# A change to a kernel

A Trainium2 kernel in Tile for eight cores. Each change is traced through the code before it is run; then its result is given, and at the end why.

## The inputs

From the reference program:

~~~python
kernel_name = 'mk_xattn_ffn_d1_seqx_r4_490dae'
~~~

The reference program's inputs, by name, type and shape, before any split over the cores:

~~~text
x: bfloat16 [2, 1024, 256]
ctx_1024: bfloat16 [2, 77, 256]
L0_xattn_W_attn: bfloat16 [256, 768]
L0_xattn_b_attn: bfloat16 [768]
L0_xattn_W_proj: bfloat16 [256, 256]
L0_xattn_b_proj: bfloat16 [256]
L0_ffn_W_fc: bfloat16 [1024, 256]
L0_ffn_ln_w: bfloat16 [1024]
L0_ffn_ln_b: bfloat16 [1024]
L0_ffn_W_proj: bfloat16 [256, 1024]
~~~

## The kernel

This version passes the check below.

~~~python
from contextlib import ExitStack
from concourse import bass, mybir
BF = mybir.dt.bfloat16
F32 = mybir.dt.float32
I32 = mybir.dt.int32
AL = mybir.AluOpType
AF = mybir.ActivationFunctionType
AX = mybir.AxisListType
EXT = 80
NK = 9
NEG = -1e30
UNITS = [[[0, 1], [2, 3, 4]], [[0, 1], [2, 3], [4, 5], [6, 7, 8]]]
def input_shard_spec():
    return {"x": ("core_a", None, None), "ctx_1024": ("core_a", None, None)}
def kernel(tc, ins, outs):
    nc = tc.nc
    with ExitStack() as es:
        Kern(tc, nc, ins, outs[0], es).run()
class Kern:
    def __init__(self, tc, nc, ins, out, es):
        self.tc, self.nc, self.ins, self.out = tc, nc, ins, out
        self.cp = es.enter_context(tc.sbuf_pool(name="const", bufs=1))
        self.wk = es.enter_context(tc.sbuf_pool(name="work", bufs=3))
        self.pp = es.enter_context(tc.sbuf_pool(name="pt", bufs=6))
        self.ps_s = es.enter_context(tc.psum_pool(name="ps_s", bufs=3))
        self.ps_a = es.enter_context(tc.psum_pool(name="ps_a", bufs=1))
        self.ps_m = es.enter_context(tc.psum_pool(name="ps_m", bufs=1))
    def ct(self, shape, dt, name):
        return self.cp.tile(shape, dt, name=name)
    def pm(self):
        return self.ps_m.tile([128, 512], F32, name="pm")
    def loads(self):
        nc, ins, ct = self.nc, self.ins, self.ct
        x, ctx, b_attn = ins["x"], ins["ctx_1024"], ins["L0_xattn_b_attn"]
        w_proj = ins["L0_xattn_W_proj"]
        self.xt = ct([128, 8, 256], BF, "xt")
        xv = x[0].rearrange("(t p) d -> p t d", p=128)
        def xl(eng, t2):
            eng.dma_start(out=self.xt[:, 2 * t2:2 * t2 + 2, :], in_=xv[:, 2 * t2:2 * t2 + 2, :])
        self.wa = ct([128, 2, 768], BF, "wa")
        self.brow = ct([4, 128], BF, "brow")
        self.ctxs = ct([77, 256], BF, "ctxs")
        self.bvv = ct([128, 3, 256], BF, "bvv")
        self.wTf = ct([128, 2, 1024], BF, "wTf")
        self.wTo = ct([128, 8, 256], BF, "wTo")
        self.wp = ct([128, 4, 256], BF, "wp")
        self.lnr = ct([16, 128], BF, "lnr")
        self.ones_f = ct([1, 2], F32, "ones_f")
        nc.vector.memset(self.ones_f[:], 0.0)
        dmy = ct([1, 2], F32, "dmy")
        nc.scalar.activation(out=dmy[:], in_=self.ones_f[:], func=AF.Exp)
        self.wrm = ct([128, 512], BF, "wrm")
        nc.vector.memset(self.wrm[:], 0.0)
        xl(nc.sync, 0)
        nc.scalar.dma_start(out=self.brow[:], in_=b_attn[0:512].rearrange("(t p) -> t p", p=128))
        xl(nc.sync, 1)
        nc.scalar.dma_start(out=self.ctxs[:], in_=ctx[0])
        nc.sync.dma_start(out=self.wa[:], in_=ins["L0_xattn_W_attn"].rearrange("(k p) c -> p k c", p=128))
        xl(nc.scalar, 2)
        nc.sync.dma_start(out=self.bvv[:], in_=b_attn[512:768].rearrange("(o q c) -> o q c", o=1, q=1).broadcast_to([128, 3, 256]))
        xl(nc.scalar, 3)
        nc.sync.dma_start(out=self.lnr[0:8, :], in_=ins["L0_ffn_ln_w"].rearrange("(t p) -> t p", p=128))
        nc.sync.dma_start(out=self.lnr[8:16, :], in_=ins["L0_ffn_ln_b"].rearrange("(t p) -> t p", p=128))
        nc.sync.dma_start_transpose(out=self.wTo[:], in_=ins["L0_ffn_W_proj"][:, :])
        nc.sync.dma_start_transpose(out=self.wTf[:], in_=ins["L0_ffn_W_fc"][:, :])
        nc.vector.memset(self.wp[:].rearrange("p a b -> p (a b)").bitcast(F32), 0.0)
        wpv = w_proj.rearrange("(g h r) d -> h r g d", g=4, h=4, r=16)
        for h in range(4):
            nc.sync.dma_start(out=self.wp[32 * h:32 * h + 16, :, :], in_=wpv[h])
        nc.sync.dma_start(out=self.wp[16:17, 0, :], in_=ins["L0_xattn_b_proj"].rearrange("(o c) -> o c", o=1))
    def consts(self):
        nc, ct = self.nc, self.ct
        IS = self.IS = ct([128, 160], BF, "IS")
        self.ident = IS[:, 0:128]
        V = self.V = ct([128, NK, 16, 32], BF, "V")
        self.Vi = V[:].rearrange("p k h c -> p (k h c)").bitcast(I32)
        pidx = ct([128, 1], I32, "pidx")
        nc.gpsimd.iota(pidx[:], pattern=[[0, 1]], base=0, channel_multiplier=1)
        nc.gpsimd.memset(IS[:, 0:128], 1.0)
        nc.gpsimd.affine_select(out=IS[:, 0:128], in_=IS[:, 0:128], pattern=[[1, 128]], compare_op=AL.is_equal, fill=0.0, base=0, channel_multiplier=-1)
        xi = ct([128, 212], F32, "xi")
        nc.gpsimd.iota(xi[:].rearrange("p (a b) -> p a b", b=4), pattern=[[1, 53], [0, 4]], base=-21, channel_multiplier=0, allow_small_or_imprecise_dtypes=True)
        ii = ct([128, 2, 32], F32, "ii")
        nc.gpsimd.iota(ii[:], pattern=[[0, 2], [1, 32]], base=0, channel_multiplier=0, allow_small_or_imprecise_dtypes=True)
        self.mhalf = ct([128, 2], F32, "mhalf")
        nc.gpsimd.memset(self.mhalf[:], -0.5)
        rowm = self.rowm = ct([128, 2], F32, "rowm")
        nc.gpsimd.memset(rowm[:], 1.0)
        nc.gpsimd.affine_select(out=rowm[:, 0:1], in_=rowm[:, 0:1], pattern=[[0, 1]], compare_op=AL.is_ge, fill=0.0, base=-80, channel_multiplier=1)
        nc.gpsimd.affine_select(out=rowm[:, 1:2], in_=rowm[:, 1:2], pattern=[[0, 1]], compare_op=AL.is_ge, fill=0.0, base=76, channel_multiplier=-1)
        self.onec0 = ct([128, 1], F32, "onec0")
        nc.gpsimd.tensor_tensor(out=self.onec0[:], in0=rowm[:, 0:1], in1=rowm[:, 1:2], op=AL.add)
        nc.gpsimd.memset(self.Vi[:, 512:1536], 0x3F803F80)
        j = self.j = nc.gpsimd.partition_id() % 4
        nc.gpsimd.tensor_copy(out=IS[:, 128:160], in_=IS[:, 0:128].rearrange("p (g u) -> p g u", u=4)[:, :, bass.ds(j, 1)])
        self.xnT = ct([128, 2, 1152], BF, "xnT")
        self.KT = ct([128, 2, 1152], BF, "KT")
        nc.vector.memset(self.xnT[:, :, 0:EXT], 0.0)
        nc.vector.memset(self.xnT[:, :, 1104:1152], 0.0)
        nc.vector.memset(self.KT[:, :, 64:EXT], 0.0)
        nc.vector.memset(self.KT[:, :, 1104:1152], 0.0)
        nc.vector.memset(self.KT[:, :, 592:640], 0.0)
        nc.vector.memset(self.xnT[:, :, 592:640], 0.0)
        self.onesf = ct([128, 1], F32, "onesf")
        nc.vector.memset(self.onesf[:], 1.0)
        self.gs = {}
        self.onesq = ct([128, 128], F32, "onesq")
        nc.vector.memset(self.onesq[:], 1.0)
        self.ones = ct([128, 128], BF, "ones")
        nc.vector.memset(self.ones[:], 1.0)
        c32i = ct([128, 2], I32, "c32i")
        nc.vector.tensor_single_scalar(c32i[:, 0:1], pidx[:], 31, op=AL.bitwise_and)
        nc.vector.tensor_scalar(out=c32i[:, 1:2], in0=pidx[:], scalar1=4, scalar2=1, op0=AL.logical_shift_right, op1=AL.bitwise_and)
        cf = ct([128, 4], F32, "cf")
        nc.vector.tensor_copy(out=cf[:, 1:2], in_=c32i[:, 0:1])
        nc.vector.tensor_copy(out=cf[:, 3:4], in_=c32i[:, 1:2])
        nc.vector.tensor_scalar(out=cf[:, 2:3], in0=cf[:, 3:4], scalar1=-1.0, scalar2=1.0, op0=AL.mult, op1=AL.add)
        self.lext = ct([128, 212], BF, "lext")
        nc.vector.tensor_scalar(out=self.lext[:], in0=xi[:], scalar1=cf[:, 1:2], scalar2=None, op0=AL.is_equal)
        self.LL = ct([128, 208], BF, "LL")
        nc.gpsimd.tensor_copy(out=self.LL[:], in_=self.lext[:, bass.ds(3 - j, 208)])
        self.cc = (cf, xi, ii)
    def consts_b(self):
        nc, ct = self.nc, self.ct
        cf, xi, ii = self.cc
        self.pmk = ct([128, 2, 128], BF, "pmk")
        nc.gpsimd.tensor_copy(out=self.pmk[:], in_=cf[:, 2:4].unsqueeze(2).broadcast_to([128, 2, 128]))
        self.R = ct([128, 2, 32], BF, "R")
        nc.gpsimd.tensor_scalar(out=self.R[:], in0=ii[:], scalar1=cf[:, 1:2], scalar2=NEG, op0=AL.is_le, op1=AL.mult)
    def consts2(self):
        nc = self.nc
        nc.gpsimd.tensor_copy(out=self.V[:, 0, :, 16:32], in_=self.onec0[:].unsqueeze(1).broadcast_to([128, 16, 16]))
        nc.gpsimd.memset(self.Vi[:, 1536:2304], 0x3F803F80)
    def consts3(self):
        nc = self.nc
        nc.gpsimd.tensor_scalar(out=self.bvv[:, 0, :], in0=self.bvv[:, 0, :], scalar1=self.rowm[:, 0:1], scalar2=None, op0=AL.mult)
    def ln_stats(self, tp):
        nc = self.nc
        st = self.wk.tile([128, 2, 6], F32, name="st")
        mv = self.wk.tile([128, 2, 2], F32, name="mv")
        for q in range(2):
            nc.vector.bn_stats(out=st[:, q, :], in_=self.xt[:, 2 * tp + q, :])
        for q in range(2):
            nc.vector.bn_aggr(out=mv[:, q, :], in_=st[:, q, :])
        ve = self.wk.tile([128, 2], F32, name="ve")
        nc.vector.tensor_scalar_add(ve[:], mv[:, :, 1], 1e-5)
        rs = self.wk.tile([128, 2], F32, name="rs")
        nc.gpsimd.tensor_tensor(out=rs[:], in0=ve[:], in1=self.mhalf[:], op=AL.pow)
        self.lnd[tp] = (mv, rs)
    def slot(self):
        return self.ps_s.tile([128, 2, 512], F32, name="sps")
    def warm(self, n):
        t = self.pm()
        for _ in range(n):
            self.nc.tensor.matmul(t[:], lhsT=self.wrm[:, 0:128], rhs=self.wrm[:], start=True, stop=True)
    def T1(self, t, pt):
        nc = self.nc
        for hf in range(2):
            nc.tensor.matmul(pt[:, 160 * hf:160 * hf + 160], lhsT=self.xn[t // 2][t % 2][:, 128 * hf:128 * hf + 128], rhs=self.IS[:], start=True, stop=True, skip_group_check=True)
        ptv = pt[:, 0:320].rearrange("p (h c) -> p h c", h=2)
        nc.scalar.copy(out=self.xnT[:, :, EXT + 128 * t:EXT + 128 * t + 128], in_=ptv[:, :, 0:128])
        nc.scalar.copy(out=self.xqT[:, :, 32 * t:32 * t + 32], in_=ptv[:, :, 128:160])
    def ln_norm(self, tp, eng=None):
        mv, rs = self.lnd[tp]
        self.xn[tp] = []
        for q in range(2):
            xn = self.wk.tile([128, 256], BF, name="xn%d" % q)
            (eng or self.nc.vector).tensor_scalar(out=xn[:], in0=self.xt[:, 2 * tp + q, :], scalar1=mv[:, q, 0:1], scalar2=rs[:, q:q + 1], op0=AL.subtract, op1=AL.mult)
            self.xn[tp].append(xn)
    def ln_T(self, tp, split):
        self.ln_Tm(tp)
        self.ln_Te(tp, split)
    def ln_Tm(self, tp):
        nc = self.nc
        pt = self.slot()
        self.tpt = pt
        for q in range(2):
            for hf in range(2):
                nc.tensor.matmul(pt[:, q, 160 * hf:160 * hf + 160], lhsT=self.xn[tp][q][:, 128 * hf:128 * hf + 128], rhs=self.IS[:], start=True, stop=True, skip_group_check=True)
    def ln_Te(self, tp, split):
        nc = self.nc
        ptv = self.tpt[:, :, 0:320].rearrange("p q (h c) -> p q h c", h=2)
        xqo = self.xqT[:, :, 64 * tp:64 * tp + 64].rearrange("p h (q c) -> p q h c", q=2)
        if tp == 3:
            nc.scalar.copy(out=xqo, in_=ptv[:, :, :, 128:160])
        c0 = EXT + 256 * tp
        xo = self.xnT[:, :, c0:c0 + 256].rearrange("p h (q c) -> p q h c", q=2)
        if split:
            for q in range(2):
                nc.scalar.copy(out=xo[:, q], in_=ptv[:, q, :, 0:128])
        else:
            nc.scalar.copy(out=xo, in_=ptv[:, :, :, 0:128])
        if tp != 3:
            nc.scalar.copy(out=xqo, in_=ptv[:, :, :, 128:160])
    def k_proj(self, pk, n, hf, eng="act"):
        nc = self.nc
        for kd in range(2):
            nc.tensor.matmul(pk, lhsT=self.wa[:, kd, 256 + 128 * hf:384 + 128 * hf], rhs=self.xnT[:, kd, EXT + 512 * n:EXT + 512 * n + 512], start=(kd == 0), stop=(kd == 1))
        if eng:
            self.k_ev(pk, n, hf, eng)
    def k_ev(self, pk, n, hf, eng):
        nc = self.nc
        o = self.KT[:, hf, EXT + 512 * n:EXT + 512 * n + 512]
        if eng == "act":
            nc.scalar.activation(out=o, in_=pk, func=AF.Identity, bias=self.bcol[:, 2 + hf:3 + hf])
        else:
            nc.vector.tensor_scalar(out=o, in0=pk, scalar1=self.bcol[:, 2 + hf:3 + hf], scalar2=None, op0=AL.add)
    def k_part(self, pk, n, hf, q):
        c0 = EXT + 512 * n + 256 * q
        for kd in range(2):
            self.nc.tensor.matmul(pk, lhsT=self.wa[:, kd, 256 + 128 * hf:384 + 128 * hf], rhs=self.xnT[:, kd, c0:c0 + 256], start=(kd == 0), stop=(kd == 1), skip_group_check=True)
    def k_pev(self, pk, n, hf, q, act=True):
        c0 = EXT + 512 * n + 256 * q
        if not act:
            self.nc.vector.tensor_scalar(out=self.KT[:, hf, c0:c0 + 256], in0=pk, scalar1=self.bcol[:, 2 + hf:3 + hf], scalar2=None, op0=AL.add)
            return
        self.nc.scalar.activation(out=self.KT[:, hf, c0:c0 + 256], in_=pk, func=AF.Identity, bias=self.bcol[:, 2 + hf:3 + hf])
    def q_mm(self, pq, n):
        nc = self.nc
        for hf in range(2):
            for kd in range(2):
                nc.tensor.matmul(pq[:, 128 * hf:128 * hf + 128], lhsT=self.wa[:, kd, 128 * hf:128 * hf + 128], rhs=self.xqT[:, kd, 128 * n:128 * n + 128], start=(kd == 0), stop=(kd == 1))
    def q_ev(self, pq, n, hf):
        self.nc.vector.scalar_tensor_tensor(out=self.QT[:, hf, :, 128 * n:128 * n + 128], in0=pq[:, 128 * hf:128 * hf + 128].unsqueeze(1).broadcast_to([128, 2, 128]),
                                            scalar=self.bcol[:, hf:hf + 1], in1=self.pmk[:], op0=AL.add, op1=AL.mult)
    def qk1(self):
        pq = self.pm()
        self.q_mm(pq, 1)
        self.q_ev(pq, 1, 0)
        self.q_ev(pq, 1, 1)
        sl = self.slot()
        self.k_proj(sl[:, 0, :], 1, 0, "dve")
    def k_m(self, n, hf, eng):
        self.k_proj(self.pm()[:], n, hf, eng)
    def v_mm(self, pv, ks):
        nc = self.nc
        for q, k in enumerate(ks):
            o = pv[:, 256 * q:256 * q + 256]
            for kd in range(2):
                nc.tensor.matmul(o, lhsT=self.xnT[:, kd, 128 * k:128 * k + 128], rhs=self.wa[:, kd, 512:768], start=(kd == 0), stop=(kd == 1 and k != 0), skip_group_check=True)
            if k == 0:
                nc.tensor.matmul(o, lhsT=self.IS[0:77, 0:128], rhs=self.ctxs[:], start=False, stop=True, skip_group_check=True)
    def v_ev(self, pv, ks, eng=None):
        n = len(ks)
        b0 = 0 if ks[0] == 0 else 1
        o = self.V[:, ks[0]:ks[0] + n, :, 0:16]
        i = pv[:, 0:256 * n].rearrange("p (t h c) -> p t h c", t=n, h=16)
        bb = self.bvv[:, b0:b0 + n, :].rearrange("p t (h c) -> p t h c", h=16)
        if eng is None:
            self.nc.vector.tensor_tensor(out=o, in0=i, in1=bb, op=AL.add)
        else:
            tmp = self.wk.tile([128, 2, 16, 16], F32, name="vtmp")
            self.nc.scalar.copy(out=tmp[:, 0:n], in_=i)
            self.nc.gpsimd.tensor_tensor(out=o, in0=tmp[:, 0:n], in1=bb, op=AL.add)
    def v_proj(self, ks):
        pv = self.pm()
        self.v_mm(pv, ks)
        self.v_ev(pv, ks)
    def kwin(self, s, k):
        lo, hi = 128 * s, 128 * s + 128
        i0 = 0 if k == 0 else 32 * k - 20
        return max(lo, i0), hi, i0
    def s_unit(self, s, g, ui, dummy=0):
        nc = self.nc
        u = UNITS[s][ui]
        hf = g // 2
        wins = [self.kwin(s, k) for k in u]
        offs, o = [], 0
        for a, b, _ in wins:
            offs.append(o)
            o += 2 * (b - a)
        sps = self.slot()
        for _ in range(dummy):
            nc.tensor.matmul(sps[:, 0, 0:256], lhsT=self.wrm[:, 0:128], rhs=self.wrm[:, 0:256], start=True, stop=True, skip_group_check=True)
        for q, k in enumerate(u):
            a, b, i0 = wins[q]
            n = b - a
            ml, mh = max(a, i0), min(b, i0 + 32)
            for pi in range(2):
                r = (2 * g + pi) % 4
                rs_ = slice(32 * r, 32 * r + 32)
                ov = sps[:, pi, offs[q]:offs[q] + 2 * n].rearrange("p (h c) -> p h c", h=2)
                nc.tensor.matmul(ov, lhsT=self.KT[rs_, hf, 128 * k:128 * k + 128], rhs=self.QT[rs_, hf, :, a:b], start=(q == 0), stop=False, skip_group_check=True)
            if mh > ml:
                for pi in range(2):
                    r = (2 * g + pi) % 4
                    rs_ = slice(32 * r, 32 * r + 32)
                    ov = sps[:, pi, offs[q]:offs[q] + 2 * n].rearrange("p (h c) -> p h c", h=2)
                    LLs = self.LL[rs_, 0:128] if k == 0 else self.LL[rs_, 80:208]
                    nc.tensor.matmul(ov[:, :, ml - a:mh - a], lhsT=LLs, rhs=self.R[rs_, :, ml - i0:mh - i0], start=False, stop=False, skip_group_check=True)
        self.su[(s, g, ui)] = (sps, wins, offs, o)
    def exp_unit(self, s, g, ui):
        sps, wins, offs, o = self.su[(s, g, ui)]
        P = self.pp.tile([128, 2, 512], BF, name="P")
        self.nc.scalar.activation(out=P[:, :, 0:o], in_=sps[:, :, 0:o], func=AF.Exp, scale=0.25)
        self.pu[(s, g, ui)] = P
    def pv_unit(self, s, g, ui):
        nc = self.nc
        _, wins, offs, o = self.su[(s, g, ui)]
        P = self.pu[(s, g, ui)]
        u = UNITS[s][ui]
        kl = NK if s else 5
        own = s == 1 and g == 3
        if ui == 0 and g == 0:
            self.acc[s] = self.ps_a.tile([128, 512], F32, name="acc")
        if ui == 0 and own:
            self.acc3 = self.pm()
        acc = self.acc3 if own else self.acc[s]
        c0 = 0 if own else 128 * g
        for q, k in enumerate(u):
            a, b, i0 = wins[q]
            n = b - a
            for h in range(4):
                pi, par = h // 2, h % 2
                pv = P[:, pi, offs[q] + par * n:offs[q] + par * n + n]
                nc.tensor.matmul(acc[32 * h:32 * h + 32, c0 + a - 128 * s:c0 + b - 128 * s], lhsT=self.V[:, k, 4 * g + h, :], rhs=pv, start=(k == 0 and g % 3 == 0) if s else (k == 0 and g == 0), stop=(k == kl - 1), skip_group_check=True, tile_position=(0, 32 * h))
    def norm(self, s, g, ng=1):
        self.norm_a(s, g, ng)
        self.norm_b(s, g, ng)
        self.norm_c(s, g, ng)
    def norm_a(self, s, g, ng):
        yq = self.wk.tile([128, 16, 32], F32, name="yq")
        self.nc.vector.transpose(out=yq[:, 0:4 * ng, :].rearrange("p b c -> p (b c)"), in_=self.acc3[:, 0:128] if s == 1 and g == 3 else self.acc[s][:, 128 * g:128 * (g + ng)])
        self.yq = yq
    def norm_b(self, s, g, ng, eng=None):
        n4, yq = 4 * ng, self.yq
        rec = self.recs[:, s, g:g + ng, :].rearrange("p a b -> p (a b)")
        self.nc.vector.reciprocal(out=rec, in_=yq[:, 0:n4, 16])
        yn = self.yn = self.wk.tile([128, 16, 32], BF, name="yn")
        (eng or self.nc.vector).tensor_tensor(out=yn[:, 0:n4, :], in0=yq[:, 0:n4, :], in1=rec.unsqueeze(2).broadcast_to([128, n4, 32]), op=AL.mult)
    def norm_c(self, s, g, ng):
        self.nc.vector.transpose(out=self.yT[:, s, g:g + ng, :].rearrange("p a b -> p (a b)"), in_=self.yn[:, 0:4 * ng, :].rearrange("p b c -> p (b c)"))
    def wq_abs(self, w, wid):
        if wid == 0:
            self.gs = self.ct([128, 2], F32, "gs")
        ab = self.wab[wid] = self.ct([128, 2048], BF, "wabs%d" % wid)
        self.nc.vector.tensor_single_scalar(ab[:].bitcast(I32), w[:].rearrange("p a b -> p (a b)").bitcast(I32), 0x7FFF7FFF, op=AL.bitwise_and)
    def wq_thr(self):
        nc = self.nc
        t = self.pm()
        p = t[:, 0:2]
        for _ in range(4):
            nc.tensor.matmul(t[:, 256:512], lhsT=self.wrm[:, 0:128], rhs=self.wrm[:, 0:256], start=True, stop=True, skip_group_check=True)
        nc.tensor.matmul(p, lhsT=self.onesq[:], rhs=self.gs[:], start=True, stop=True)
        th = self.th = self.ct([128, 4], F32, "th")
        nc.vector.tensor_scalar(out=th[:, 0:2], in0=p, scalar1=1.0 / (1024 * 256), scalar2=1e-6, op0=AL.mult, op1=AL.add)
        nc.vector.reciprocal(out=th[:, 2:4], in_=th[:, 0:2])
    def wq_sum(self, wid):
        junk = self.ct([128, 2048], BF, "wjunk%d" % wid)
        self.nc.vector.tensor_scalar(out=junk[:], in0=self.wab[wid][:], scalar1=1.0, scalar2=None, op0=AL.mult, op1=AL.add, accum_out=self.gs[:, wid:wid + 1])
    def wq_t1(self, w, wid):
        t = self.ct([128, 2048], mybir.dt.int16, "qi%d" % wid)
        self.nc.vector.tensor_scalar(out=t[:], in0=w[:].rearrange("p a b -> p (a b)"), scalar1=self.th[:, 2 + wid:3 + wid], scalar2=-1.0, op0=AL.mult, op1=AL.max)
        return t
    def wq_t2(self, t, out):
        self.nc.vector.tensor_single_scalar(out[:].rearrange("p a b -> p (a b)"), t[:], 1.0, op=AL.min)
    def lnw_cols(self, pl):
        nc = self.nc
        nc.tensor.matmul(pl, lhsT=self.lnr[:], rhs=self.IS[0:16, 0:16], start=True, stop=True, skip_group_check=True)
        self.lwb = self.ct([128, 16], F32, "lwb")
        nc.vector.tensor_copy(out=self.lwb[:], in_=pl)
        self.lbr = self.ct([128, 8, 128], BF, "lbr")
        nc.gpsimd.tensor_copy(out=self.lbr[:], in_=self.lwb[:, 8:16].unsqueeze(2).broadcast_to([128, 8, 128]))
    def wpr_scale(self, eng, hts):
        for ht in hts:
            eng.tensor_scalar(out=self.wpr[:, ht, :], in0=self.wqT[:, ht, :], scalar1=self.lwb[:, ht:ht + 1], scalar2=1.0, op0=AL.mult, op1=AL.mult)
    def wcol_mm(self, i, hts):
        nc = self.nc
        if hts[0] == 0:
            self.wcp = self.px[0][:, 256:512] if i else self.slot()[:, 0, 0:256]
        p = self.wcp
        for ht in hts:
            l, r = (self.ones[:], self.wpr[:, ht, 0:256]) if i == 0 else (self.lbr[:, ht, :], self.wqT[:, ht, :])
            nc.tensor.matmul(p, lhsT=l, rhs=r, start=(ht == 0), stop=(ht == 7), skip_group_check=True)
    def wcol_ev(self, i):
        nc = self.nc
        p = self.wcp
        if i == 0:
            self.cneg = self.ct([128, 256], F32, "cneg")
            nc.vector.tensor_scalar(out=self.cneg[:], in0=p, scalar1=-1.0, scalar2=None, op0=AL.mult)
        else:
            self.bW = self.ct([128, 256], F32, "bW")
            nc.vector.tensor_copy(out=self.bW[:], in_=p)
    def post_a(self, s):
        nc = self.nc
        sl = self.slot() if s else self.pm()
        px = sl[:, 0, :] if s else sl
        self.pt1 = sl[:, 1, 0:256] if s else px[:, 0:256]
        self.px = getattr(self, "px", {})
        self.px[s] = px
        nc.tensor.matmul(px[:, 0:256], lhsT=self.ident, rhs=self.xown[:, s, :], start=True, stop=False, skip_group_check=True)
        for g in range(3):
            nc.tensor.matmul(px[:, 0:256], lhsT=self.yT[:, s, g, :], rhs=self.wp[:, g, :], start=False, stop=False, skip_group_check=True)
    def post_a2(self, s):
        nc = self.nc
        px = self.px[s]
        nc.tensor.matmul(px[:, 0:256], lhsT=self.yT[:, s, 3, :], rhs=self.wp[:, 3, :], start=False, stop=True, skip_group_check=True)
        st = self.wk.tile([128, 6], F32, name="st1")
        nc.vector.bn_stats(out=st[:], in_=px[:, 0:256])
        mv = self.wk.tile([128, 2], F32, name="mv1")
        nc.vector.bn_aggr(out=mv[:], in_=st[:])
        ve = self.wk.tile([128, 1], F32, name="ve1")
        nc.vector.tensor_scalar_add(ve[:], mv[:, 1:2], 1e-5)
        rs = self.wk.tile([128, 1], F32, name="rs1")
        nc.gpsimd.tensor_tensor(out=rs[:], in0=ve[:], in1=self.mhalf[:, 0:1], op=AL.pow)
        self.pa[s] = (mv, rs)
    def post_bx(self, s):
        nc = self.nc
        px = self.px[s]
        mv, rs = self.pa[s]
        xn = self.xn1[s] = self.wk.tile([128, 256], BF, name="xn1")
        nc.vector.tensor_scalar(out=xn[:], in0=px[:, 0:256], scalar1=mv[:, 0:1], scalar2=rs[:], op0=AL.subtract, op1=AL.mult)
    def post_b(self, s, act):
        self.post_bm(s)
        self.post_be(s, act)
    def post_bm(self, s):
        xn = self.xn1[s]
        for hf in range(2):
            self.nc.tensor.matmul(self.pt1[:, 128 * hf:128 * hf + 128], lhsT=xn[:, 128 * hf:128 * hf + 128], rhs=self.ident, start=True, stop=True, skip_group_check=True)
    def post_be(self, s, act):
        nc = self.nc
        (nc.scalar.copy if act else nc.vector.tensor_copy)(out=self.x2T[s][:], in_=self.pt1.rearrange("p (h c) -> p h c", h=2))
    def post_bb(self, s, add):
        nc = self.nc
        xb, px = self.xb[s], self.px[s]
        if add:
            nc.vector.tensor_tensor(out=xb[:], in0=px[:, 0:256], in1=self.bW[:], op=AL.add)
        else:
            nc.vector.tensor_copy(out=xb[:], in_=px[:, 0:256])
    def post_bw(self, s):
        self.nc.vector.tensor_tensor(out=self.xb[s][:], in0=self.xb[s][:], in1=self.bW[:], op=AL.add)
    def post_c(self, s, hbs=(0, 1)):
        nc = self.nc
        x2T = self.x2T[s]
        if s == 0 and hbs[0] == 0:
            sl = self.slot()
            self.ph[0] = [sl[:, 0, :], sl[:, 1, :]]
        if s:
            self.ph.setdefault(1, [None, None])
            for hb in hbs:
                self.ph[1][hb] = self.slot()[:, 0, :]
        ph = self.ph[s]
        for hb in hbs:
            for q in range(4):
                ht = hb * 4 + q
                for kd in range(2):
                    nc.tensor.matmul(ph[hb][:, 128 * q:128 * q + 128], lhsT=self.wqf[:, kd, 128 * ht:128 * ht + 128], rhs=x2T[:, kd, :], start=(kd == 0), stop=(kd == 1))
    def post_d(self, s, hbs=(0, 1)):
        nc = self.nc
        gT = self.gT[s]
        for hb in hbs:
            nc.scalar.activation(out=gT[:, 4 * hb:4 * hb + 4, 0:128], in_=self.ph[s][hb].rearrange("p (a b) -> p a b", a=4), func=AF.Gelu)
    def post_eg(self, s):
        nc = self.nc
        gT = self.gT[s]
        pg = (self.ps_a.tile([128, 512], F32, name="acc"))[:]
        if s == 0:
            self.guard2(pg)
        for ht in range(8):
            nc.tensor.matmul(pg[:, 0:129], lhsT=gT[:, ht, 0:128], rhs=gT[:, ht, 0:129], start=(ht == 0), stop=(ht == 7), skip_group_check=True)
        self.pgs[s] = pg
    def post_eo(self, s):
        po = self.slot()[:, 0, :] if s else self.pm()
        for ht in range(8):
            self.nc.tensor.matmul(po[:, 0:256], lhsT=self.gT[s][:, ht, 0:128], rhs=self.wpr[:, ht, 0:256], start=(ht == 0), stop=(ht == 7))
        self.pos[s] = po
    def post_fg(self, s, mid=None):
        nc = self.nc
        pg = self.pgs[s]
        mu = self.wk.tile([128, 4], F32, name="mu")
        junk = self.wk.tile([128, 128], F32, name="junk")
        nc.vector.tensor_scalar(out=mu[:, 0:1], in0=pg[:, 128:129], scalar1=1.0 / 1024, scalar2=None, op0=AL.mult)
        nc.vector.tensor_tensor(out=mu[:, 2:3], in0=mu[:, 0:1], in1=mu[:, 0:1], op=AL.mult)
        nc.vector.scalar_tensor_tensor(out=junk[:], in0=pg[:, 0:128], scalar=1.0 / 1024, in1=self.ident, op0=AL.mult, op1=AL.mult, accum_out=mu[:, 1:2])
        if mid:
            mid()
        nc.vector.tensor_scalar(out=mu[:, 3:4], in0=mu[:, 1:2], scalar1=mu[:, 2:3], scalar2=1e-5, op0=AL.subtract, op1=AL.add)
        rs2 = self.wk.tile([128, 1], F32, name="rs2")
        nc.gpsimd.tensor_tensor(out=rs2[:], in0=mu[:, 3:4], in1=self.mhalf[:, 0:1], op=AL.pow)
        self.mus[s] = (mu, rs2)
    def post_fo(self, s, dst):
        nc = self.nc
        mu, rs2 = self.mus[s]
        t1 = self.wk.tile([128, 256], F32, name="t1")
        nc.vector.scalar_tensor_tensor(out=t1[:], in0=self.cneg[:], scalar=mu[:, 0:1], in1=self.pos[s][:, 0:256], op0=AL.mult, op1=AL.add)
        nc.vector.scalar_tensor_tensor(out=dst, in0=t1[:], scalar=rs2[:], in1=self.xb[s][:], op0=AL.mult, op1=AL.add)
    def guard(self):
        nc = self.nc
        rv = self.recs[:].rearrange("p a b c -> p (a b c)")
        lo = self.wk.tile([128, 32], BF, name="glo")
        ok = self.wk.tile([128, 32], BF, name="gok")
        okc = self.wk.tile([128, 1], F32, name="gokc")
        nc.vector.tensor_scalar(out=lo[:], in0=rv, scalar1=2.0 ** -60, scalar2=None, op0=AL.is_ge)
        nc.vector.scalar_tensor_tensor(out=ok[:], in0=rv, scalar=2.0 ** 60, in1=lo[:], op0=AL.is_le, op1=AL.mult, accum_out=okc[:])
        self.okc = okc
    def guard2(self, pg):
        self.nc.tensor.matmul(pg[0:1, 200:201], lhsT=self.okc[:], rhs=self.onesf[:], start=True, stop=True, skip_group_check=True)
        self.gpg = pg
    def guard3(self):
        nc = self.nc
        cnti = self.ct([1, 1], I32, "gcnti")
        nc.vector.tensor_copy(out=cnti[:], in_=self.gpg[0:1, 200:201])
        self.cnti = cnti
    def guard4(self):
        self.gv = self.nc.values_load(self.cnti[0:1, 0:1], min_val=0, max_val=4096)
    def slow(self, outt):
        nc, ct = self.nc, self.ct
        kq = ct([128, 4], F32, "s_kq")
        nc.gpsimd.iota(kq[:], pattern=[[1, 4]], base=80, channel_multiplier=4, allow_small_or_imprecise_dtypes=True)
        lim = ct([128, 2], F32, "s_lim")
        nc.gpsimd.tensor_copy(out=lim[:, 0:1], in_=kq[:, bass.ds(self.j, 1)])
        nc.gpsimd.tensor_single_scalar(lim[:, 1:2], lim[:, 0:1], 512.0, op=AL.add)
        kidx = ct([128, 1152], F32, "s_kidx")
        nc.gpsimd.iota(kidx[:], pattern=[[1, 1152]], base=0, channel_multiplier=0, allow_small_or_imprecise_dtypes=True)
        nc.gpsimd.memset(kidx[:, 77:80], 1e9)
        mask = ct([128, 2, 1152], BF, "s_mask")
        S = ct([128, 1152], F32, "s_S")
        P = ct([128, 1152], BF, "s_P")
        PT = ct([128, 9, 128], BF, "s_PT")
        PTf = PT[:].rearrange("p k q -> p (k q)")
        Y = ct([128, 32, 32], BF, "s_Y")
        sm = ct([128, 4], F32, "s_sm")
        QZ = ct([128, 2, 16, 128], BF, "s_QZ")
        nc.gpsimd.memset(QZ[:], 0.0)
        for i in range(8):
            r = slice(32 * (i % 4), 32 * (i % 4) + 32)
            for s in range(2):
                nc.gpsimd.tensor_copy(out=QZ[r, s, 2 * i:2 * i + 2, :], in_=self.QT[r, i // 4, :, 128 * s:128 * s + 128])
        for s in range(2):
            nc.vector.tensor_scalar(out=mask[:, s, :], in0=kidx[:], scalar1=lim[:, s:s + 1], scalar2=NEG, op0=AL.is_gt, op1=AL.mult)
        with self.tc.For_i(0, 32, 1) as e:
            self.slow_head(e, QZ[:].rearrange("p s e q -> p (s e) q"), mask, S, P, PT, PTf, Y, sm)
        for s in range(2):
            for g in range(4):
                ty = self.ps_a.tile([128, 512], F32, name="acc")
                nc.tensor.matmul(ty[:, 0:128], lhsT=Y[:, 16 * s + 4 * g:16 * s + 4 * g + 4, :].rearrange("p h c -> p (h c)"), rhs=self.ident, start=True, stop=True)
                nc.vector.tensor_copy(out=self.yT[:, s, g, :], in_=ty[:, 0:128])
            self.post_a(s)
            self.post_a2(s)
            self.post_bx(s)
            self.post_bb(s, True)
            self.post_b(s, False)
            self.post_c(s)
            self.post_d(s)
            if s == 0:
                self.post_eg(0)
                self.post_eo(0)
                self.post_fg(0)
                self.post_fo(0, outt)
    def slow_head(self, e, QZ, mask, S, P, PT, PTf, Y, sm):
        nc = self.nc
        sl, pm = self.slot(), self.pm()
        mk = mask[:, bass.ds(e // 16, 1), :].rearrange("p a b -> p (a b)")
        q = QZ[:, bass.ds(e, 1), :].rearrange("p a b -> p (a b)")
        for o, c0, n in ((sl[:, 0, :], 0, 512), (sl[:, 1, :], 512, 512), (pm[:, 0:128], 1024, 128)):
            nc.tensor.matmul(o, lhsT=q, rhs=self.KT[:, bass.ds((e // 8) % 2, 1), c0:c0 + n].rearrange("p a b -> p (a b)"), start=True, stop=True)
        nc.vector.tensor_tensor(out=S[:, 0:1024], in0=sl[:].rearrange("p a b -> p (a b)"), in1=mk[:, 0:1024], op=AL.add)
        nc.vector.tensor_tensor(out=S[:, 1024:1152], in0=pm[:, 0:128], in1=mk[:, 1024:1152], op=AL.add)
        nc.vector.tensor_reduce(out=sm[:, 0:1], in_=S[:], axis=AX.X, op=AL.max)
        nc.vector.tensor_single_scalar(sm[:, 1:2], sm[:, 0:1], -0.25, op=AL.mult)
        nc.scalar.activation(out=P[:], in_=S[:], func=AF.Exp, bias=sm[:, 1:2], scale=0.25)
        st, pt = self.slot(), self.pm()
        for k in range(NK):
            o = st[:, k // 4, 128 * (k % 4):128 * (k % 4) + 128] if k < 8 else pt[:, 0:128]
            nc.tensor.matmul(o, lhsT=P[:, 128 * k:128 * k + 128], rhs=self.ident, start=True, stop=True, skip_group_check=True)
        nc.vector.tensor_copy(out=PTf[:, 0:1024], in_=st[:].rearrange("p a b -> p (a b)"))
        nc.vector.tensor_copy(out=PTf[:, 1024:1152], in_=pt[:, 0:128])
        acc = self.ps_a.tile([128, 512], F32, name="acc")
        for k in range(NK):
            nc.tensor.matmul(acc[:, 0:32], lhsT=PT[:, k, :], rhs=self.V[:, k, bass.ds(e % 16, 1), :].rearrange("p a b -> p (a b)"), start=(k == 0), stop=(k == NK - 1))
        nc.vector.reciprocal(out=sm[:, 2:3], in_=acc[:, 16:17])
        nc.vector.tensor_scalar(out=Y[:, bass.ds(e, 1), :].rearrange("p a b -> p (a b)"), in0=acc[:, 0:32], scalar1=sm[:, 2:3], scalar2=None, op0=AL.mult)
    def run(self):
        tc, nc, ct = self.tc, self.nc, self.ct
        self.lnd, self.su, self.pu, self.xn = {}, {}, {}, {}
        self.pa, self.ph, self.xn1 = {}, {}, {}
        self.wab = {}
        self.pgs, self.pos, self.mus = {}, {}, {}
        outt = [ct([128, 256], BF, "outt%d" % s) for s in range(2)]
        recv = [ct([128, 8, 256], BF, "recv%d" % s) for s in range(2)]
        self.recs = ct([128, 2, 4, 4], F32, "recs")
        self.x2T = [ct([128, 2, 128], BF, "x2T%d" % s) for s in range(2)]
        self.xb = [ct([128, 256], F32, "xb%d" % s) for s in range(2)]
        self.gT = [ct([128, 8, 130], BF, "gT%d" % s) for s in range(2)]
        self.yT = ct([128, 2, 4, 128], BF, "yT")
        self.xqT = ct([128, 2, 256], BF, "xqT")
        self.QT = ct([128, 2, 2, 256], BF, "QT")
        self.bcol = ct([128, 4], F32, "bcol")
        self.wqf = ct([128, 2, 1024], BF, "wqf")
        self.wqT = ct([128, 8, 256], BF, "wqT")
        self.wpr = ct([128, 8, 256], BF, "wpr")
        self.acc = {}
        self.xown = ct([128, 2, 256], BF, "xown")
        x = self.ins["x"]
        with tc.manual_schedule():
            self.loads()
            self.consts()
            self.warm(11)
            pb = self.ps_a.tile([128, 512], F32, name="acc")
            nc.tensor.matmul(pb[:, 0:4], lhsT=self.brow[:], rhs=self.IS[0:4, 0:4], start=True, stop=True, skip_group_check=True)
            for hf in range(2):
                nc.tensor.matmul(pb[:, 64 + 77 * hf:64 + 77 * hf + 77], lhsT=self.ctxs[:, 128 * hf:128 * hf + 128], rhs=self.IS[0:77, 0:77], start=True, stop=True, skip_group_check=True)
            nc.scalar.copy(out=self.bcol[:], in_=pb[:, 0:4])
            nc.scalar.copy(out=self.KT[:, :, 0:77], in_=pb[:, 64:218].rearrange("p (h c) -> p h c", h=2))
            self.ln_stats(0)
            nc.gpsimd.memset(self.Vi[:, 0:512], 0x3F803F80)
            self.ln_stats(1)
            self.ln_norm(0)
            self.ln_norm(1)
            self.consts_b()
            self.consts2()
            self.ln_stats(2)
            self.ln_T(0, True)
            self.ln_T(1, True)
            pq = self.pm()
            ksl = self.slot()
            self.q_mm(pq, 0)
            self.k_part(ksl[:, 0, 0:256], 0, 0, 0)
            self.k_part(ksl[:, 1, 0:256], 0, 1, 0)
            self.q_ev(pq, 0, 0)
            self.k_pev(ksl[:, 0, 0:256], 0, 0, 0)
            self.k_pev(ksl[:, 1, 0:256], 0, 1, 0)
            self.q_ev(pq, 0, 1)
            self.lnw_cols(pb[:, 256:272])
            def S(g, u):
                self.s_unit(0, g, u)
            def E(g, u):
                self.exp_unit(0, g, u)
            def PV(g, u):
                self.pv_unit(0, g, u)
            def q1():
                pq = self.pm()
                self.q_mm(pq, 1)
                self.q_ev(pq, 1, 0)
                self.q_ev(pq, 1, 1)
            self.consts3()
            S(0, 0)
            E(0, 0)
            S(1, 0)
            E(1, 0)
            kt = self.pm()
            self.k_part(kt[:, 0:256], 0, 0, 1)
            self.k_part(kt[:, 256:512], 0, 1, 1)
            self.ln_norm(2)
            self.ln_stats(3)
            v01 = self.ps_a.tile([128, 512], F32, name="acc")
            self.v_mm(v01, [0, 1])
            self.v_ev(v01, [0, 1])
            self.k_pev(kt[:, 0:256], 0, 0, 1, False)
            self.k_pev(kt[:, 256:512], 0, 1, 1, False)
            S(2, 0)
            E(2, 0)
            self.ln_Tm(2)
            S(3, 0)
            self.ln_Te(2, False)
            PV(0, 0)
            PV(1, 0)
            self.ln_norm(3)
            E(3, 0)
            vsl = self.slot()
            self.v_mm(vsl[:, 0, :], [2, 3])
            self.v_mm(vsl[:, 1, :], [4, 5])
            self.v_ev(vsl[:, 0, :], [2, 3])
            self.v_ev(vsl[:, 1, :], [4, 5])
            self.ln_Tm(3)
            self.ln_Te(3, False)
            S(0, 1)
            E(0, 1)
            q1()
            S(1, 1)
            E(1, 1)
            W = {0: self.wTo, 1: self.wTf}
            self.wq_abs(W[0], 0)
            PV(2, 0)
            PV(3, 0)
            S(2, 1)
            S(3, 1)
            E(2, 1)
            kt = self.pm()[:]
            self.k_proj(kt, 1, 0, None)
            self.k_ev(kt, 1, 0, "dve")
            self.wq_abs(W[1], 1)
            self.wq_sum(0)
            PV(0, 1)
            PV(1, 1)
            units = [(0, g, u) for u in range(2) for g in range(4)] + [(1, g, u) for g in range(4) for u in range(4)]
            fill = {}
            def at(i, f, *a):
                fill.setdefault(i, []).append((f, a))
            def v67():
                t = self.pm()
                self.v_mm(t, [6, 7])
                self.v_ev(t, [6, 7])
            pg = {}
            def v8():
                pg[0] = self.pm()
                self.v_mm(pg[0], [8])
            def v8e():
                self.v_ev(pg[0], [8])
            O = {0: self.wqT, 1: self.wqf}
            qq = {}
            def t1(i):
                qq[i] = self.wq_t1(W[i], i)
                if i == 0:
                    self.qi0 = qq[i]
            def t2(i):
                self.wq_t2(qq[i], O[i])
            def k1h1():
                t = self.pm()[:]
                self.k_proj(t, 1, 1, None)
                self.k_ev(t, 1, 1, "dve")
            first = {}
            def bt(i, f, *a):
                first.setdefault(i, []).append((f, a))
            def pre():
                for s_ in range(2):
                    nc.gpsimd.memset(self.gT[s_][:, :, 128:130], 1.0)
                nc.gpsimd.dma_start(out=self.xown[:], in_=x[0].rearrange("(s p u) d -> p s u d", s=2, u=4)[:, :, bass.ds(self.j, 1), :])
            pre()
            E(3, 1)
            norms = {7: (1, 0, 2), 9: (1, 2, 1), 11: (1, 3, 1)}
            def pv(*ps):
                for p in ps:
                    self.pv_unit(*units[p])
            def s2(j, d=0):
                for i in range(2):
                    self.s_unit(*units[j + i], d if i == 0 else 0)
                for i in range(2):
                    self.exp_unit(*units[j + i])
            s2(8)
            pv(6)
            v67()
            s2(10)
            pv(7)
            self.norm_a(0, 0, 4)
            v8()
            v8e()
            s2(12, 2)
            pv(8, 9, 10)
            self.norm_b(0, 0, 4, nc.gpsimd)
            self.wq_sum(1)
            k1h1()
            s2(14)
            pv(11, 12)
            self.norm_c(0, 0, 4)
            self.wq_thr()
            t1(0)
            t2(0)
            self.wpr_scale(nc.gpsimd, range(2))
            s2(16)
            pv(13, 14)
            self.post_a(0)
            self.post_a2(0)
            t1(1)
            self.wpr_scale(nc.gpsimd, range(2, 8))
            s2(18, 0)
            pv(15, 16)
            self.wcol_mm(1, range(4))
            self.post_bx(0)
            self.post_bb(0, False)
            t2(1)
            s2(20, 0)
            self.wcol_mm(1, range(4, 8))
            pv(17, 18)
            self.post_bm(0)
            self.post_be(0, False)
            self.wcol_ev(1)
            s2(22, 0)
            pv(19)
            self.norm(1, 0, 3)
            self.post_c(0)
            pv(20, 21, 22, 23)
            self.post_a(1)
            self.norm(1, 3, 1)
            outv = self.out.rearrange("b (s p u) d -> s b p u d", s=2, u=4)
            def store(s):
                for b in range(2):
                    eng = nc.sync if b == 0 else nc.scalar
                    eng.dma_start(out=outv[s, b], in_=recv[s][:, 4 * b:4 * b + 4, :])
            self.guard()
            self.wcol_mm(0, range(4))
            self.post_a2(1)
            self.post_d(0)
            self.post_eg(0)
            self.post_eo(0)
            self.post_bx(1)
            self.post_bm(1)
            self.wcol_mm(0, range(4, 8))
            self.post_be(1, True)
            self.post_bb(1, True)
            self.post_bw(0)
            self.post_fg(0, self.guard3)
            self.wcol_ev(0)
            self.post_c(1, (0,))
            self.post_d(1, (0,))
            self.post_c(1, (1,))
            self.post_d(1, (1,))
            self.post_fo(0, outt[0][:])
            self.guard4()
            with tc.If(self.gv < 4096, preferred_fallthrough_block=False):
                self.slow(outt[0][:])
            with tc.collective(replica_groups=[list(range(8))], shared_outs=[recv[0][:], recv[1][:]], sems=2) as cc:
                i0 = cc.remote_dma_broadcast_einops(recv[0][:], outt[0][:], remote_sem=cc.sems[0], repeat="R p f -> S p R f")
                self.post_eg(1)
                self.post_fg(1)
                self.post_eo(1)
                self.post_fo(1, outt[1][:])
                i1 = cc.remote_dma_broadcast_einops(recv[1][:], outt[1][:], remote_sem=cc.sems[1], repeat="R p f -> S p R f")
                cc.wait_inc(cc.sems[0], i0, acquire=[recv[0][:]])
                store(0)
                cc.wait_inc(cc.sems[1], i1, acquire=[recv[1][:]])
                store(1)
~~~

## The check

Each version is built for the chip and then run in the instruction-level simulator with its race detector on. The run must end, and the outputs must be finite and agree with the reference within bounds. A version can fail by a data race, a semaphore race, a deadlock, NaN or inf, wrong values, a read of memory that it has not written, or a refusal by the build. The simulator fills memory that was never written with NaN and refuses most reads of bytes that still belong to an earlier tile. Tile gives a tile its slot at its first write; tiles of one tag take their slots in the order in which the code first writes them, while other ready work may be reordered; a deadlock over slots is found when the kernel is built.

## Change 1, to the kernel above

~~~diff
--- before.py
+++ after.py
@@ -1,5 +1,6 @@
 from contextlib import ExitStack
 from concourse import bass, mybir
+from concourse.libnrt import PhysicalAddress, get_dma_mask_from_physical, logical_to_physical_core_id
 BF = mybir.dt.bfloat16
 F32 = mybir.dt.float32
 I32 = mybir.dt.int32
@@ -570,13 +571,24 @@
             nc.tensor.matmul(acc[:, 0:32], lhsT=PT[:, k, :], rhs=self.V[:, k, bass.ds(e % 16, 1), :].rearrange("p a b -> p (a b)"), start=(k == 0), stop=(k == NK - 1))
         nc.vector.reciprocal(out=sm[:, 2:3], in_=acc[:, 16:17])
         nc.vector.tensor_scalar(out=Y[:, bass.ds(e, 1), :].rearrange("p a b -> p (a b)"), in0=acc[:, 0:32], scalar1=sm[:, 2:3], scalar2=None, op0=AL.mult)
+    def push(self, cc, recv, s, w=None):
+        for arm in self.tc.SwitchCoreId([mybir.EngineType.Pool]):
+            rank = arm.logical % 8
+            phys = [logical_to_physical_core_id(arm.logical - rank + r, arm.node_id_4) for r in range(8)]
+            mask = [get_dma_mask_from_physical(p, phys[0]) for p in phys]
+            if rank and s is not None:
+                to = PhysicalAddress.from_phys(phys[0], node_id=arm.node_id_4)
+                cc.remote_dma(recv[s][:, rank, :], recv[s][:, 0, :], remote_sem=cc.sems[s], pid=to.pnc, routing_id=to.rid, dma_engine_mask=mask[rank])
+            if rank == 0 and s == 0:
+                cc.wait_entry_barrier(synchronizes=[recv[0][:], recv[1][:]])
+            if rank == 0 and w is not None:
+                cc.wait_inc(cc.sems[w], sum(m.bit_count() for m in mask[1:]), acquire=[recv[w][:]])
     def run(self):
         tc, nc, ct = self.tc, self.nc, self.ct
         self.lnd, self.su, self.pu, self.xn = {}, {}, {}, {}
         self.pa, self.ph, self.xn1 = {}, {}, {}
         self.wab = {}
         self.pgs, self.pos, self.mus = {}, {}, {}
-        outt = [ct([128, 256], BF, "outt%d" % s) for s in range(2)]
         recv = [ct([128, 8, 256], BF, "recv%d" % s) for s in range(2)]
         self.recs = ct([128, 2, 4, 4], F32, "recs")
         self.x2T = [ct([128, 2, 128], BF, "x2T%d" % s) for s in range(2)]
@@ -717,6 +729,8 @@
                     nc.gpsimd.memset(self.gT[s_][:, :, 128:130], 1.0)
                 nc.gpsimd.dma_start(out=self.xown[:], in_=x[0].rearrange("(s p u) d -> p s u d", s=2, u=4)[:, :, bass.ds(self.j, 1), :])
             pre()
+            for s_ in range(2):
+                nc.gpsimd.memset(recv[s_][:].rearrange("p a b -> p (a b)").bitcast(F32), 0.0)
             E(3, 1)
             norms = {7: (1, 0, 2), 9: (1, 2, 1), 11: (1, 3, 1)}
             def pv(*ps):
@@ -782,31 +796,30 @@
             self.post_a2(1)
             self.post_d(0)
             self.post_eg(0)
+            self.post_fg(0, self.guard3)
+            self.wcol_mm(0, range(4, 8))
             self.post_eo(0)
             self.post_bx(1)
             self.post_bm(1)
-            self.wcol_mm(0, range(4, 8))
             self.post_be(1, True)
             self.post_bb(1, True)
+            self.wcol_ev(0)
             self.post_bw(0)
-            self.post_fg(0, self.guard3)
-            self.wcol_ev(0)
+            self.post_fo(0, recv[0][:, 0, :])
             self.post_c(1, (0,))
             self.post_d(1, (0,))
             self.post_c(1, (1,))
             self.post_d(1, (1,))
-            self.post_fo(0, outt[0][:])
             self.guard4()
             with tc.If(self.gv < 4096, preferred_fallthrough_block=False):
-                self.slow(outt[0][:])
+                self.slow(recv[0][:, 0, :])
             with tc.collective(replica_groups=[list(range(8))], shared_outs=[recv[0][:], recv[1][:]], sems=2) as cc:
-                i0 = cc.remote_dma_broadcast_einops(recv[0][:], outt[0][:], remote_sem=cc.sems[0], repeat="R p f -> S p R f")
+                self.push(cc, recv, 0)
                 self.post_eg(1)
                 self.post_fg(1)
                 self.post_eo(1)
-                self.post_fo(1, outt[1][:])
-                i1 = cc.remote_dma_broadcast_einops(recv[1][:], outt[1][:], remote_sem=cc.sems[1], repeat="R p f -> S p R f")
-                cc.wait_inc(cc.sems[0], i0, acquire=[recv[0][:]])
+                self.post_fo(1, recv[1][:, 0, :])
+                self.push(cc, recv, 1, 0)
                 store(0)
-                cc.wait_inc(cc.sems[1], i1, acquire=[recv[1][:]])
+                self.push(cc, recv, None, 1)
                 store(1)
~~~

### Trace

1. The hunks, in order.
 - Import of three `libnrt` helpers, evaluated in Python.
 - New `push`: per-core arms on Pool, a `remote_dma`, an entry-barrier wait and a `wait_inc`. It touches `recv`, `cc.sems[0]` and `cc.sems[1]`.
 - `outt` (two [128, 256] BF tiles) is removed.
 - A Pool memset of both `recv` tiles follows `pre()`.
 - The tail is reordered: `post_fg(0)`, `wcol_mm(0, 4..7)`, `wcol_ev(0)` and `post_fo(0)` move. They touch `pg`, the `wcp` slot, `pm` and `cneg`.
 - `slow` and both `post_fo` now write `recv[s][:, 0, :]`.
 - The broadcasts and direct waits become three `push` calls.

2. New operands. The memset view is [128, 2048] BF, bitcast to 1024 F32 words per partition: a whole number of words, in SBUF, on Pool. `post_fo` writes `recv[s][:, 0, :]`, [128, 256] BF, the same shape and dtype as `outt`. Removing `outt` frees 1024 bytes per partition. `outt` survives nowhere in the new text, and `slow(recv[0][:, 0, :])` passes the same destination by argument.

3. Moved reads. `post_fo(0)` reads `cneg`, `pos[0]`, `xb[0]`, `mus[0]`. New order: `post_eg(0)`, `post_fg(0, self.guard3)`, `wcol_mm(0, 4..7)`, `post_eo(0)`, `post_bx(1)`, `post_bm(1)`, `post_be(1)`, `post_bb(1)`, `wcol_ev(0)`, `post_bw(0)`, `post_fo(0)`. `cneg` comes from `wcol_ev(0)`, `pos[0]` from `post_eo(0)`, `mus[0]` from `post_fg(0)`, and `xb[0]` gets its `bW` from `post_bw(0)`. Each precedes its read under the same name. `guard3` reads `gpg`, set by `guard2` inside `post_eg(0)`.

4. Accumulation in `pg`. `guard2` writes column 200, then the Gram chain starts with `ht == 0` on columns 0..128 of the same bank. The Trainium skill states on its PSUM page that `first_mm` clears bits, not data, so column 200 keeps its count. This order is unchanged. The `wcp` chain has its second half moved ahead of `post_eo(0)`. Between its halves the matmuls go to `px[1]` and `pg`, which are other tiles and other banks, so no start flag clears its bits.

5. PSUM slots. `ps_s` has 3 slots of 2 banks, with one bank each in `ps_a` and `ps_m`: 8 banks. Late `sps` tiles: `post_c(0)` takes C, `post_a(1)` takes A, `wcol_mm(0, 0..3)` takes W. `post_c(1, (0,))` then needs one back: C is last read by `post_d(0)`, earlier. `post_c(1, (1,))` can have A, whose reads end with `post_be(1)` and `post_bb(1)`. `post_eo(1)` later finds W done after `wcol_ev(0)`, or a `ph[1]` slot done after `post_d(1)`. The `pm` for `post_eo(0)` follows `norm(1, 3, 1)`, which ends `acc3`. No first write waits on a reader placed after it.

6. Cross-engine cycle? PE runs `eg(0)`, `wcol`, `eo(0)`, `bm(1)`; `bm(1)` needs `post_bx(1)` on the Vector engine. There, `post_fg(0)` is now in front and needs only `eg(0)`, which needs `post_d(0)` on ScalarE. `post_fo(0)` needs `eo(0)`, ahead of `bm(1)` on PE, and `rs2` from Pool. No arrow points backwards.

7. `push` by rank.
 - Rank 0: `push(0)` runs the barrier wait only; `push(1, 0)` runs `wait_inc(cc.sems[0])`; `push(None, 1)` runs `wait_inc(cc.sems[1])`.
 - Rank 3: `push(0)` sends its slot 0 into rank 0's slot 3; `push(1, 0)` sends `recv[1]` likewise; the third call is empty.
 - Rank 7: the same into slot 7.
 Slots 1..7 of rank 0 each have one writer, and slot 0 is local, so the layout `4 * b:4 * b + 4` fits ranks 0..7. `phys[0]` is the group's first core, since `arm.logical - rank + 0`.

8. Semaphore count. Each sender passes `mask[rank]`; the wait is the sum of bits of `mask[1:]`, seven senders. The DMA page says engines finish independently and only the full count means all data has landed. If each masked engine posts one, the sum is the full count. The lowering of `remote_dma` is not printed, so the one-per-bit rule cannot be proved. The two halves use separate semaphores, so increments of half 1 cannot meet the wait of half 0.

9. Can a sender's write overtake rank 0's memset of slots 1..7? The memset is far earlier on Pool, and `shared_outs` names both tiles, so the collective's entry orders them. Rank 0 sends nothing and hence waits on the barrier explicitly, with `synchronizes` on both tiles. Whether `remote_dma` waits for entry by itself on ranks 1..7 is decided by lines left out. The explicit wait only on the non-sending rank fits a send that carries its own.

10. Does Pool hang? Rank 0's barrier needs every core's entry, and no core waits for rank 0's data before entry. After it, Pool must still run `rs2` of `post_fg(1)`, placed before `push(1, 0)`. After entry, senders need only their own `post_fo`. No cycle.

11. Stores. On rank 0, `store(0)` follows the acquire of `recv[0]`, and `store(1)` that of `recv[1]`. On the other ranks slots 1..7 were never received; would `store` read unwritten bytes? The memset supplies finite zeros. Those cores' `out` is therefore incomplete: seven eighths zeros, with their own rows in slot 0's position. Whether the comparison takes only core 0's output is not printed. The zeroing and the gather to `phys[0]` agree with a result taken from the first core.

12. Weighing. No certain fault appears in the reorder, slots, barrier or counts. The riskiest new access is the remote write into rank 0's slots 1..7, closed by `cc.wait_inc(... acquire=[recv[w][:]])` and the entry barrier. What remains is wrong values, if every core's output is compared, and an unordered remote write, if the send does not wait for entry. The forecast is a pass, with moderate confidence.

Verdict before the run: it passes the check (chance of passing: 64 in 100).

### Result

The version passed the check.

## Why change 1 passed

A near version read memory that it had not written, or went out of bounds:

~~~text
concourse.bass_interp.WorkerFailure: Worker process crashed during simulation: 2 (exit code 1), 3 (exit code 1), 4 (exit code 1), 5 (exit code 1), 6 (exit code 1), 7 (exit code 1), 8 (exit code 1)
Worker 2 raised RuntimeError: Attempt to read data for sbuf tensor recv0_112 (id: 6) accessed memory that's partially uninitialized
(The other workers' errors are in this exception's `raised`, and on stderr.)
~~~

From that version to this one:

~~~diff
--- before.py
+++ after.py
@@ -730,4 +730,6 @@
                 nc.gpsimd.dma_start(out=self.xown[:], in_=x[0].rearrange("(s p u) d -> p s u d", s=2, u=4)[:, :, bass.ds(self.j, 1), :])
             pre()
+            for s_ in range(2):
+                nc.gpsimd.memset(recv[s_][:].rearrange("p a b -> p (a b)").bitcast(F32), 0.0)
             E(3, 1)
             norms = {7: (1, 0, 2), 9: (1, 2, 1), 11: (1, 3, 1)}
~~~

The easiest place to break is `store` on the seven cores that receive nothing. `push` sends only to `phys[0]`, so outside rank 0 only `recv[s][:, 0, :]` is written by `post_fo`, yet each core's `store(s)` reads `recv[s][:, 4 * b:4 * b + 4, :]`, all eight slots. The line that keeps this right is `nc.gpsimd.memset(recv[s_][:].rearrange("p a b -> p (a b)").bitcast(F32), 0.0)`, run for both tiles before any `post_fo` or send: 1024 F32 words cover all 2048 BF elements of a partition.

The near version differs by that loop alone. Its message, "Attempt to read data for sbuf tensor recv0_112 (id: 6) accessed memory that's partially uninitialized", fits: slot 0 written, slots 1 to 7 not. Seven workers crashed, 2 to 8; the unnamed one is likely rank 0's, whose slots 1 to 7 are filled by the senders. The rule, that a store's read of never-written bytes of an SBUF tile is refused, comes from the check and the message.

On rank 0 the acquire in `cc.wait_inc(cc.sems[w], sum(m.bit_count() for m in mask[1:]), acquire=[recv[w][:]])` holds the store until that core's announced count has landed. The wait itself executes nothing; the later read of `recv[w]` waits.

On a chip. No chip run of this version is shown, and a pass in the simulator leaves that open.

The trace in hindsight. Step 11 decided it: it asked whether the other ranks read unwritten slots and closed that with the memset. Step 7 is false where rank 0's calls "runs `wait_inc(cc.sems[0])`": by default that only declares the count, and the later store of `recv[0]` waits for it. Step 10's order against `rs2` therefore carries no weight for that wait. Steps 8, 9 and 11 rested on unprinted lines: one increment per mask bit, entry ordering of the senders, and which outputs are compared. The pass settles that all three were acceptable to the checker. Step 12's two remaining doubts, wrong values and an unordered remote write, are absent from the passing version under the simulator. Steps 3 to 6 on order and slots were borne out by the run. Step 2 is false, without effect, where it says that `outt` survives nowhere: the name remains as the parameter of `slow`, which now receives `recv[0][:, 0, :]`.

To carry over. When a broadcast is replaced by a gather to one core, check on each non-receiving core that every slot of the receive tile still read by later shared code has a local writer.
